# A change to a kernel

A Trainium2 kernel in raw Bass. Each change is traced through the code before it is run; then its result is given, and at the end why.

## The inputs

From the reference program:

~~~python
kernel_name = 'mk_flamingo_gated_d1_seqx_r4_8be621'
~~~

The reference program's inputs, by name, type and shape:

~~~text
x: float32 [16, 128, 512]
ctx_1024: float32 [16, 128, 256]
fside_BxSx2_0: float32 [16, 128, 2]
g_xattn: float32 [1]
g_ffn: float32 [1]
L0_xattn_Wq: float32 [512, 512]
L0_xattn_Wkv: float32 [256, 1024]
L0_xattn_Wout: float32 [512, 512]
L0_xattn_bout: float32 [512]
L0_ffn_gate_w: float32 [16, 512]
L0_ffn_w1: float32 [16, 704, 512]
L0_ffn_w2: float32 [16, 512, 352]
L0_ffn_shared_w1: float32 [1408, 512]
L0_ffn_shared_w2: float32 [512, 704]
~~~

## The kernel

This version passes the check below. Parts that the changes do not touch are left out, as marked.

~~~python
from contextlib import ExitStack
import concourse.bass as bass
from concourse import mybir
F32 = mybir.dt.float32
F32R = mybir.dt.float32r
I32 = mybir.dt.int32
U32 = mybir.dt.uint32
ALU = mybir.AluOpType
ACT = mybir.ActivationFunctionType
AX = mybir.AxisListType
P = 128
BATCHES = 16
D = 512
DC = D // P
# ... lines 15 to 20 left out
TOKENS = BATCHES * P
EXPERTS = 16
TOPK = 6
WIDTH = 352
WC = [(0, 128), (128, 128), (256, 96)]
SHARED = 2
BLOCK = 128
# ... lines 28 to 30 left out
BLOCKS = TOKENS * TOPK // BLOCK + EXPERTS
# ... lines 32 to 34 left out
ROW = D + EXPERTS
T_EXPERT, T_ROW, T_W1, T_W2, T_N = 0, 1, 2, 3, 4
# ... lines 37 to 73 left out
def need(eng, sem, value):
    if isinstance(value, int) and value <= 0:
        return
    eng.wait_ge(sem, value)
def waits_apart(eng, passed, *waits):
    for sem, v in waits:
        need(eng, sem, v)
    if any(not isinstance(v, int) for _, v in waits):
        eng.sem_inc(passed, 1)
class Chain:
    def __init__(self, eng, sem, per, block):
        self.eng, self.sem, self.per, self.base, self.k = eng, sem, per, block * per, 0
    def step(self, instruction):
        self.k += 1
        instruction.then_inc(self.sem, 1)
    def sync(self, passed=None, *others):
        if passed:
            waits_apart(self.eng, passed, (self.sem, self.base + self.k), *others)
        else:
            need(self.eng, self.sem, self.base + self.k)
    def end(self):
        assert self.k == self.per, (self.k, self.per)
def rounds(eng, blocks, depth, peeled, one_round):
    def place(r, k):
        return (r - k, (r - k) % 2, (r - k) // 2)
# ... lines 99 to 105 left out
def build(nc, x, ctx_t, pos, wq, wkv, wout, bout, gates, gate_w, w1, w2, cf, out):
# ... lines 107 to 111 left out
    with ExitStack() as whole:
        def sb(stack, name, shape, dt=F32):
            return stack.enter_context(nc.sbuf_tensor(name, shape, dt))
# ... lines 115 to 118 left out
        def sem(name):
            return whole.enter_context(nc.semaphore(name))
        bank = [whole.enter_context(nc.psum_tensor(f"bank{i}", [P, 512], F32)) for i in range(8)]
# ... lines 122 to 126 left out
        table = sb(whole, "table", [1, T_N * BLOCKS], I32)
# ... lines 128 to 134 left out
        w_hi_made, w1_made, w2_made = sem("w_hi_made"), sem("w1_made"), sem("w2_made")
# ... lines 136 to 143 left out
        def split_w1(pool, e):
# ... lines 145 to 150 left out
            for d in range(DC):
                pool.wait_ge(w_hi_made, 11 * e + 2 * d + 2)
                for half in range(2):
                    nc.gpsimd.tensor_tensor(w1_lo[d][half][:, s], w1_raw[:, d, halves[half]],
                                            w1_hi[d][half][:, s].bitcast(F32), ALU.subtract).then_inc(w1_made, 1)
        def split_w2(pool, e):
# ... lines 157 to 161 left out
            for c, (_, m) in enumerate(WC):
                nc.gpsimd.tensor_tensor(w2_lo[c][0:m, s], w2_raw[0:m, c, :], w2_hi[c][0:m, s].bitcast(F32),
                                        ALU.subtract).then_inc(w2_made, 1)
        def load_after_split(pool, e):
            pool.wait_ge(w1_made, 8 * e)
            pool.wait_ge(w2_made, 3 * e)
            load_w(nc.gpsimd, e)
        phase_a(nc, sb, sem, bank, const, ident, table, table_dram, table_p, table_in, ends_i, pad_at, pads_out,
                slots_all, y_step, tanh2, scattered, load_w, split_w1, split_w2, load_after_split, twice,
                x, ctx_t, pos, wq, wkv, wout, bout, gates, gate_w, cf, rows, x1_rows, x2_rows)
        phase_b(nc, sb, sem, bank, const, ident, table, table_in, ends_i, pad_at, pads_out, slots_all, y_step, tanh2,
                scattered, split_w1, split_w2, load_after_split, w1_hi, w1_lo, w2_hi, w2_lo, w1_made, w2_made, h_mm, y_mm,
                rows, y_rows, x1_rows, x2_rows, out)
def phase_a(nc, sb, sem, bank, const, ident, table, table_dram, table_p, table_in, ends_i, pad_at, pads_out,
            slots_all, y_step, tanh2, scattered, load_w, split_w1, split_w2, load_after_split, twice,
            x, ctx_t, pos, wq, wkv, wout, bout, gates, gate_w, cf, rows, x1_rows, x2_rows):
    with ExitStack() as st:
# ... lines 179 to 188 left out
        gate_hi = t("gate_hi", [P, DC, EXPERTS], F32R)
        gate_raw, gate_lo = twice(st, "gate_raw", "gate_lo", [P, DC, EXPERTS])
# ... lines 191 to 226 left out
        row = two("row", [P, ROW])
        x2_hi, x2_lo = t("x2_hi", [P, DC, P], F32R), t("x2_lo", [P, DC, P], F32R)
        gmax, gneg, gsum, grec = (t(n, [P, 1]) for n in ("gmax", "gneg", "gsum", "grec"))
        gexp, prob = t("gexp", [P, EXPERTS]), t("prob", [P, EXPERTS])
# ... lines 231 to 244 left out
        w_hi_done, w_lo_done = sem("w_hi_done"), sem("w_lo_done")
# ... lines 246 to 255 left out
        score_mm, shifted, exp_done, prob_mm, prob_done, pv_mm = (
            sem(n) for n in ("score_mm", "shifted", "exp_done", "prob_mm", "prob_done", "pv_mm"))
# ... lines 258 to 260 left out
        var2, rstd2_done, row_done, x2_mm, x2_hi_done, x2_lo_done, gate_mm = (
            sem(n) for n in ("var2", "rstd2_done", "row_done", "x2_mm", "x2_hi_done", "x2_lo_done", "gate_mm"))
# ... lines 263 to 282 stand in the diff
        def earlier(at, u, back):
            return (at(ATTEND), u - back) if u >= back else (at(TAIL), u - back + GROUPS)
        @block.sync
        def _(sp):
# ... lines 287 to 292 left out
            def first_pads(experts):
                for e in experts:
                    first = sp.value_load(pad_at[0:1, e:e + 1], min_val=e * CAP, max_val=e * CAP + TOKENS)
                    sp.dma_start(rows[bass.ds(first, P), :], pad_zeros).then_inc(pads_out[0], 16)
            def one_round(at):
                if at(LOAD):
                    b, j, n = at(LOAD)
                    waits_apart(sp, passed_sp, (xn_done, b - 1))
                    waits_apart(sp, passed_sp, (c_lo_done, b))
                    if not (isinstance(b, int) and b == 0):
                        sp.dma_start(x_sb[j][:], x[b]).then_inc(x_in[j], 16)
                    sp.dma_start(c_raw[:], ctx_t[b]).then_inc(c_in, 16)
                    if isinstance(b, int) and b == 0:
# ... lines 306 to 312 left out
                if at(PLACE):
                    b, j, n = at(PLACE)
                    waits_apart(sp, passed_sp, (x1_done, b + 1))
                    sp.dma_start(x1_rows[b], x1[:]).then_inc(x1_out, 16)
                    waits_apart(sp, passed_sp, (row_done, b + 1))
                    sp.dma_start(x2_rows[b], row[j][:, 0:D]).then_inc(x2_out[j], 16)
                    if isinstance(b, int) and b == BATCHES - 1:
# ... lines 320 to 323 left out
                        sp.dma_start(table_dram, table_p[0:BLOCKS, :]).then_inc(table_out, 16)
                        first_pads(range(2, 4))
                        sp.wait_ge(table_out, 16)
                        sp.dma_start(table[:], table_dram.rearrange("(a g) c -> a (g c)", a=1)).then_inc(table_in, 16)
            rounds(sp, BATCHES, DEPTH, PEELED, one_round)
            sp.wait_ge(x1_out, BATCHES * 16)
            for j in range(2):
                sp.wait_ge(x2_out[j], BATCHES // 2 * 16)
        @block.gpsimd
        def _(pool):
            g = nc.gpsimd
            for j in range(2):
                g.memset(v_one[j][:], 1.0).then_inc(ones_done, 1)
                g.memset(row[j][:], 0.0).then_inc(init_done, 1)
# ... lines 338 to 347 left out
            def rsqrt(stat, y, chain_sem, done, b):
                ch = Chain(pool, chain_sem, 2 + 3 * NEWTON, b)
# ... lines 350 to 367 left out
            def scatter(b, j, n):
                waits_apart(pool, passed_p, (slot_done, b + 1), (wrow_done, b + 1))
# ... lines 370 to 378 left out
            def one_round(at):
# ... lines 380 to 387 left out
                if at(LOAD):
                    b, j, n = at(LOAD)
                    waits_apart(pool, passed_p, (var1, b + 1), (xn_done, b))
                    rsqrt(mean1, rstd1, newton1, rstd1_done, b)
                if at(TAIL):
                    b, j, n = at(TAIL)
                    waits_apart(pool, passed_p, (var2, b + 1), (row_done, b))
                    rsqrt(mean2, rstd2, newton2, rstd2_done, b)
                if at(PLACE):
                    if isinstance(at(PLACE)[0], int) and at(PLACE)[0] == BATCHES - 1:
                        pool.wait_ge(pv_mm, GROUPS * BATCHES)
# ... lines 399 to 404 left out
        def _(act):
# ... lines 406 to 410 left out
            def split_weights(name):
                lo, hi = parts[name]
                act.wait_ge(w_in[name], 16)
                a.activation(w_hi[:, lo:hi], w_raw[:, lo:hi], ACT.Copy).then_inc(w_hi_done, 1)
            def first_work(u):
                if u == 0:
                    split_weights("kv")
                if u == 1:
                    split_weights("o")
                    a.activation(gate_hi[:], gate_raw[:], ACT.Copy).then_inc(w_hi_done, 1)
            def attend(at, u):
                if at(ATTEND):
                    b = at(ATTEND)[0]
                    act.wait_ge(shifted, b * GROUPS + u + 1)
                    a.activation(soft[u % 2][:], soft[u % 2][:], ACT.Exp, scale=SCALE).then_inc(exp_done, 1)
                of, v = earlier(at, u, 1)
                if of:
# ... lines 428 to 430 left out
                    a.activation(soft_t[v % 2][:].rearrange("p c n -> p (c n)"), bank[4 + v % 2][:], ACT.Copy)\
                        .then_inc(prob_done, 1)
            def one_round(at):
                for u in range(GROUPS):
                    if at(PROJECT) and u == 0:
                        b = at(PROJECT)[0]
                        act.wait_ge(xt_mm, b + 1)
# ... lines 438 to 449 stand in the diff
                        need(act, o_mm, b)
                        a.activation(at_hi[:].rearrange("p c n -> p (c n)"), bank[1][:], ACT.Copy)\
                            .then_inc(at_hi_done, 1)
                    if at(PROJECT) and u == 5:
# ... lines 454 to 456 left out
                        a.activation(q_t[j][:].rearrange("p c n -> p (c n)"), bank[0][:], ACT.Copy)\
                            .then_inc(qt_done, 1)
                    if at(PROJECT) and u == 7:
# ... lines 460 to 462 left out
                        k4 = bank[0][:].rearrange("p (c n) -> p c n", c=DC)
                        a.activation(k_t[j][:, :, 0, :], k4, ACT.Copy, scale=const[:, C_EVEN:C_EVEN + 1])\
                            .then_inc(kt_done, 1)
                        a.activation(k_t[j][:, :, 1, :], k4, ACT.Copy, scale=const[:, C_ODD:C_ODD + 1])\
                            .then_inc(kt_done, 1)
                    attend(at, u)
                    if at(ATTEND) and u == 5:
                        b = at(ATTEND)[0]
                        act.wait_ge(pv_mm, b * GROUPS + 4)
                        need(act, o_mm, b)
                        a.activation(ot[0][:].rearrange("p c n -> p (c n)"), bank[6][:], ACT.Copy)\
                            .then_inc(ot_done[0], 1)
                    if at(TAIL) and u == 1:
                        b = at(TAIL)[0]
                        act.wait_ge(pv_mm, (b + 1) * GROUPS)
                        need(act, o_mm, b)
                        a.activation(ot[1][:].rearrange("p c n -> p (c n)"), bank[7][:], ACT.Copy)\
                            .then_inc(ot_done[1], 1)
                    if at(PROJECT) and isinstance(at(PROJECT)[0], int) and at(PROJECT)[0] == 0:
                        first_work(u)
                    if at(PROJECT):
                        b, j, n = at(PROJECT)
                        if u == 3:
# ... lines 486 to 488 left out
                            a.activation(v_one[j][:, :, 0:HD], bank[0][:].rearrange("p (h d) -> p h d", h=HEADS),
                                         ACT.Copy).then_inc(v_done, 1)
                    if at(LOAD) and isinstance(at(LOAD)[0], int) and at(LOAD)[0] == 0 and u == 5:
                        split_weights("q")
                    if at(LOAD) and u == 4:
                        b, j, n = at(LOAD)
                        act.wait_ge(c_in, 16 * (b + 1))
# ... lines 496 to 507 stand in the diff
            def three(dst, lhs, rhs, chunks, lhs_at, rhs_at):
                n = 0
                for c in range(chunks):
                    for l, r in ((0, 0), (0, 1), (1, 0)):
                        last = nc.tensor.matmul(dst, lhs_at(lhs[l], c), rhs_at(rhs[r], c),
                                                start=(n == 0), stop=(n == 3 * chunks - 1))
                        n += 1
                return last
            def four_transposes(dst, src):
                for c in range(DC):
                    last = nc.tensor.transpose(dst[:, c * P:(c + 1) * P], src[:, c * P:(c + 1) * P], ident)
                return last
            xt, ct, at_parts, x2 = (xt_hi, xt_lo), (c_hi, c_lo), (at_hi, at_lo), (x2_hi, x2_lo)
            pe.wait_ge(small_in, 16 * 5)
            pe.wait_ge(ones_done, 2)
            def scores(at, u):
                if at(ATTEND):
                    b, j, n = at(ATTEND)
# ... lines 526 to 530 left out
                    for c in range(2):
                        ch = 2 * (u // 4) + c
                        last = nc.tensor.matmul(bank[2 + u % 2][:, c * 2 * P:(c + 1) * 2 * P],
# ... lines 534 to 537 left out
            def probs(at, u):
                of, v = earlier(at, u, 1)
                if of:
# ... lines 541 to 543 left out
                    for h in range(4):
                        last = nc.tensor.transpose(bank[4 + v % 2][:, h * P:(h + 1) * P], soft[v % 2][:, h, :], ident)
                    last.then_inc(prob_mm, 1)
            def values(at, u):
                of, v = earlier(at, u, 2)
                if of:
                    b, j, n = of
                    pe.wait_ge(prob_done, b * GROUPS + v + 1)
                    if v == 0:
                        need(pe, half_read, b)
                        if isinstance(b, int) and b == 0:
# ... lines 555 to 560 stand in the diff
                        last = nc.tensor.matmul(bank[6 + v // 4][32 * i:32 * i + HD + 1, (v % 4) * P:(v % 4 + 1) * P],
                                                v_one[j][:, h, :], soft_t[v % 2][:, i, :], start=True, stop=True)
                    last.then_inc(pv_mm, 1)
            def project(u, b, j, n):
                if u == 0:
                    pe.wait_ge(xn_done, b + 1)
                    need(pe, kt_done, 2 * b)
                    four_transposes(bank[0], xn).then_inc(xt_mm, 1)
                if u == 1:
                    if isinstance(b, int) and b == 0:
                        pe.wait_ge(w_lo_done, 1)
                    pe.wait_ge(xt_lo_done, b + 1)
                    three(bank[0][:], xt, q_w, DC, lambda t, c: t[:, c, :], lambda w, c: w[:, c, :]).then_inc(q_mm, 1)
                if u == 2:
                    if isinstance(b, int) and b == 0:
                        pe.wait_ge(w_lo_done, 2)
                    pe.wait_ge(c_lo_done, b + 1)
                    pe.wait_ge(q_rot, 2 * (b + 1))
                    three(bank[0][:], ct, kv_w, CC, lambda t, c: t[:, c, :], lambda w, c: w[:, c, 0:D])\
                        .then_inc(k_mm, 1)
                if u == 3:
                    pe.wait_ge(k_rot, 2 * (b + 1))
                    three(bank[0][:], ct, kv_w, CC, lambda t, c: t[:, c, :], lambda w, c: w[:, c, D:2 * D])\
                        .then_inc(v_mm, 1)
                if u == 4:
                    pe.wait_ge(q_rope_done, b + 1)
                    pe.wait_ge(v_done, b + 1)
                    four_transposes(bank[0], q_rope).then_inc(qt_mm, 1)
                if u == 6:
                    pe.wait_ge(k_rope_done, b + 1)
                    pe.wait_ge(qt_done, b + 1)
# ... lines 592 to 604 stand in the diff
                    pe.wait_ge(w_lo_done, 3)
# ... lines 606 to 624 stand in the diff
                need(pe, slot_done, b)
                nc.tensor.matmul(rank_cols, const[:, C_UP:C_UP + P], mask[:], start=True, stop=False)
                nc.tensor.matmul(rank_cols, const[:, C_ONE:C_ONE + P], seen[:], start=False, stop=True)\
                    .then_inc(rank_mm, 1)
            def count():
                pe.wait_ge(seen_done, BATCHES)
                nc.tensor.matmul(rank_cols, const[:, C_ONE:C_ONE + P], seen[:], start=True, stop=True)\
                    .then_inc(count_mm, 1)
# ... lines 633 to 640 stand in the diff
                        transpose_values(*at(TAIL))
                    if u == 3:
                        probs(at, u)
                    if at(PROJECT):
                        project(u, *at(PROJECT))
                    if u != 3:
                        probs(at, u)
# ... lines 648 to 660 stand in the diff
        def _(dve):
            v = nc.vector
            def first_angles():
                dve.wait_ge(small_in, 16 * 5)
                for p in range(2):
                    o = ang[:, 0, :, 4 * p:4 * p + 4]
                    v.tensor_tensor(o, pos_in[:, :, p:p + 1].to_broadcast([P, BATCHES, 4]),
                                    const[:, None, C_FREQ:C_FREQ + 4].to_broadcast([P, BATCHES, 4]), ALU.mult)\
# ... lines 669 to 681 left out
            def split_weights(n, name):
                lo, hi = parts[name]
                dve.wait_ge(w_hi_done, n + 1)
                v.tensor_tensor(w_lo[:, lo:hi], w_raw[:, lo:hi], w_hi[:, lo:hi].bitcast(F32), ALU.subtract)\
                    .then_inc(w_lo_done, 1)
            def first_work(at, u):
# ... lines 688 to 694 left out
                if at(PROJECT) and at(PROJECT)[0] == 0:
# ... lines 696 to 698 left out
                    if u == 2:
                        for k in range(2):
                            v.memset(bank[6 + k][:], 0.0).then_inc(psum_zeros, 1)
                if at(PROJECT) and at(PROJECT)[0] == 1:
                    if u == 2:
                        split_weights(2, "o")
                        dve.wait_ge(w_hi_done, 4)
                        v.tensor_tensor(gate_lo[:], gate_raw[:], gate_hi[:].bitcast(F32), ALU.subtract)\
                            .then_inc(w_lo_done, 1)
# ... lines 708 to 714 left out
            def load(u, b, j, n):
                if u == 2:
                    dve.wait_ge(x_in[j], 16 * (n + 1))
                    v.bn_stats(stats[:], x_sb[j][:]).then_inc(stats1_done, 1)
                    waits_apart(dve, passed_v, (stats1_done, b + 1), (xn_done, b))
# ... lines 720 to 753 left out
            def normalised_row(b, j, n):
# ... lines 755 to 758 left out
                v.tensor_scalar(row[j][:, 0:D], x1[:], mean2[:, 0:1], rstd2[:, 0:1], ALU.subtract, ALU.mult)\
                    .then_inc(row_done, 1)
            def tail(u, b, j, n, ch):
                if u in (0, 2):
# ... lines 763 to 768 left out
                    for c in range(2):
                        src, scale = (w.rearrange("p (v a c e) -> p v a c e", v=4, a=2, c=2)[:, :, c]
                                      for w in (bank[6 + k][:], rsum[:, 16 * k:16 * k + 16]))
# ... lines 772 to 778 left out
                if u == 3:
                    dve.wait_ge(at_hi_done, b + 1)
                    need(dve, o_mm, b)
                    v.tensor_tensor(at_lo[:].rearrange("p c n -> p (c n)"), bank[1][:],
                                    at_hi[:].rearrange("p c n -> p (c n)").bitcast(F32), ALU.subtract)\
                        .then_inc(at_lo_done, 1)
                if u == 4:
                    dve.wait_ge(o_mm, b + 1)
                    ch.step(v.tensor_tensor(proj, bank[1][:], bout_b[:], ALU.add))
# ... lines 788 to 791 left out
                                           op0=ALU.mult, op1=ALU.add).then_inc(x1_done, 1)
                    dve.wait_ge(x1_done, b + 1)
# ... lines 794 to 810 stand in the diff
                    ch.step(v.tensor_scalar(prob[:], gexp[:], grec[:, 0:1], None, ALU.mult))
                    ch.sync(passed_v)
# ... lines 813 to 822 left out
                    v.tensor_reduce(mask[:], pick[:].rearrange("p k e -> p e k"), AX.X, ALU.add).then_inc(mask_done, 1)
                    dve.wait_ge(mask_done, b + 1)
# ... lines 825 to 832 stand in the diff
                ch.step(v.tensor_tensor(slot_e[:], rank_cols, const[:, C_CAP:C_CAP + EXPERTS],
                                        ALU.add))
                v.tensor_tensor(seen[:], seen[:], mask[:], ALU.add).then_inc(seen_done, 1)
                ch.sync()
                ch.step(v.tensor_tensor(pick_slot[:], pick[:], slot_e[:, None, :].to_broadcast([P, TOPK, EXPERTS]),
                                        ALU.mult))
                ch.sync()
                ch.step(v.tensor_reduce(slot_f[:, 0:TOPK], pick_slot[:], AX.X, ALU.add))
                ch.sync()
                need(dve, scattered[j], 16 * TOPK * n)
                v.tensor_copy(slots[j][:], slot_f[:]).then_inc(slot_done, 1)
                v.tensor_copy(slots_all[:, bass.ds(b * 8, 8)], slot_f[:]).then_inc(slots_kept, 1)
                ch.end()
            def block_table():
# ... lines 847 to 852 left out
                link(v.tensor_copy(cnt[:], rank_cols))
# ... lines 854 to 877 left out
                link(v.tensor_copy(table_p[:, T_EXPERT:T_EXPERT + 1], tb[:, 6:7]))
                link(v.tensor_tensor(past_end[:], past[:], const[:, C_TURN:C_TURN + EXPERTS], ALU.mult))
                link(v.tensor_reduce(tb[:, 7:8], past_end[:, 0:EXPERTS - 1], AX.X, ALU.add))
                link(v.tensor_scalar(table_p[:, T_W1:T_W1 + 1], tb[:, 7:8], float(WIDTH), None, ALU.mult))
                v.tensor_scalar(table_p[:, T_W2:T_W2 + 1], tb[:, 7:8], float(D), None, ALU.mult)\
# ... lines 883 to 892 stand in the diff
                    if at(TAIL) and u == 2:
# ... lines 894 to 906 stand in the diff
                        first_work(at, u)
            rounds(dve, BATCHES, DEPTH, PEELED, one_round)
def phase_b(nc, sb, sem, bank, const, ident, table, table_in, ends_i, pad_at, pads_out, slots_all, y_step, tanh2,
            scattered, split_w1, split_w2, load_after_split, w1_hi, w1_lo, w2_hi, w2_lo, w1_made, w2_made, h_mm, y_mm,
            rows, y_rows, x1_rows, x2_rows, out):
    with ExitStack() as st:
# ... lines 913 to 916 left out
        x_hi, x_lo = two("x_hi", [P, DC, P], F32R), two("x_lo", [P, DC, P], F32R)
        row_w = two("row_w", [P, 1])
        silu, act = two("silu", [P, WIDTH]), two("act", [P, 3 * P])
        a_hi, a_lo = two("a_hi", [P, 3, P], F32R), two("a_lo", [P, 3, P], F32R)
        y = two("y", [P, D])
        x1_t, gath = two("x1_t", [P, D]), two("gath", [P, TOPK, D])
        tree, comb, o_t = sb(st, "tree", [P, 3, D]), two("comb", [P, D]), two("o_t", [P, D])
        past, y_slots = sb(st, "past_ce", [P, BATCHES * 8]), sb(st, "y_slots", [P, BATCHES * 8], U32)
# ... lines 925 to 930 left out
        x_mm, x_hi_done, x_lo_done, meta_done = (sem(n) for n in ("x_mm", "xe_hi_done", "xe_lo_done", "meta_done"))
        silu_done, act_done, a_mm, a_hi_done, a_lo_done, y_done = (
# ... lines 933 to 939 stand in the diff
        def steps(eng, one_step):
            def static(i):
# ... lines 942 to 951 left out
        def tile_of(i):
            return i if i < BLOCKS else BLOCKS + (i - BLOCKS) // SHARED
        def starts_tile(i, d):
            return i is None or (0 <= i + d < STEPS and (i + d < BLOCKS or (i + d - BLOCKS) % SHARED == 0))
        def ends_tile(i, d):
            return i is None or (0 <= i + d < STEPS and (i + d < BLOCKS or (i + d - BLOCKS) % SHARED == SHARED - 1))
        def live(i, d):
            return i is None or 0 <= i + d < STEPS
        def routed(i, d):
            return i is None or i + d < BLOCKS
# ... lines 962 to 967 left out
        def _(sp):
            def pads(experts):
                for e in experts:
                    first = sp.value_load(pad_at[0:1, e:e + 1], min_val=e * CAP, max_val=e * CAP + TOKENS)
                    sp.dma_start(rows[bass.ds(first, P), :], pad_row[:]).then_inc(pads_out[e // 4], 16)
            def first_row(g):
                return sp.value_load(table[0:1, bass.ds(g * T_N + T_ROW, 1)], min_val=0, max_val=ROWS - BLOCK)
            def load(t, j, n):
                if isinstance(t, int) and t >= BLOCKS:
                    sp.wait_ge(x_mm, t - 1)
                    sp.dma_start(xr[j][:, 0:D], x2_rows[t - BLOCKS]).then_inc(x_in[j], 16)
                    return
                first = first_row(t)
                waits_apart(sp, passed, (x_mm, t - 1), (meta_done, t - 1))
                sp.dma_start(xr[j][:], rows[bass.ds(first, P), :]).then_inc(x_in[j], 16)
            def store(t, j, n):
                waits_apart(sp, passed, (y_done, t + 1))
# ... lines 985 to 989 left out
            for k in range(2):
                sp.wait_ge(scattered[k], 16 * TOPK * BATCHES // 2)
# ... lines 992 to 999 left out
            def one_step(i, at):
# ... lines 1001 to 1015 left out
                if i is not None and i - 3 >= BLOCKS and ends_tile(i, -2):
                    b = tile_of(i - 2) - BLOCKS
                    sp.wait_ge(y_done, BLOCKS + b + 1)
                    sp.dma_start(out[b], o_t[b % 2][:]).then_inc(o_out[b % 2], 16)
            steps(sp, one_step)
            for j in range(2):
                sp.wait_ge(o_out[j], 16 * BATCHES // 2)
        @block.gpsimd
        def _(pool):
# ... lines 1025 to 1036 left out
            for e in range(2, EXPERTS + SHARED):
# ... lines 1038 to 1041 left out
                waits_apart(pool, passed_pool, (h_mm, last))
                split_w1(pool, e)
                waits_apart(pool, passed_pool, (y_mm, last))
# ... lines 1045 to 1048 left out
            for j in range(2):
                pool.wait_ge(y_out[j], 16 * BLOCKS // 2)
# ... lines 1051 to 1057 left out
        def _(act_e):
            a = nc.scalar
            def y_out_of_psum(t, j, n):
                act_e.wait_ge(y_mm, t + 1)
                need(act_e, y_out[j], 16 * n)
                a.activation(y[j][:], y_bank[:], ACT.Copy).then_inc(y_done, 1)
            def x_high(t, j, n, before):
                act_e.wait_ge(x_mm, t + 1)
                need(act_e, h_mm, before)
                a.activation(x_hi[j][:].rearrange("p c n -> p (c n)"), x_bank[:], ACT.Copy).then_inc(x_hi_done, 1)
# ... lines 1068 to 1072 left out
            def gate(g, j, n):
                act_e.wait_ge(h_mm, g + 1)
                need(act_e, act_done, g - 1)
                a.activation(silu[j][:], g_bank[:, 0:WIDTH], ACT.Silu).then_inc(silu_done, 1)
            def one_step(i, at):
                if live(i, -2) and routed(i, -2):
# ... lines 1079 to 1081 left out
                if starts_tile(i, 1):
                    t, j, n = tile(i, at, 1)
                    if not isinstance(t, int) or t - 1 < BLOCKS:
                        before = t - 1
                    else:
                        before = BLOCKS + SHARED * (t - 1 - BLOCKS)
                    x_high(t, j, n, before)
                if live(i, -1):
                    a_high(*at(-1))
                if live(i, 0):
                    gate(*at(0))
            steps(act_e, one_step)
        @block.tensor
        def _(pe):
            def transpose_x(t, j, n):
                pe.wait_ge(x_in[j], 16 * (n + 1))
                need(pe, x_lo_done, t)
# ... lines 1099 to 1125 stand in the diff
                need(pe, a_lo_done, g)
                for c in range(3):
                    last = nc.tensor.transpose(a_bank[:, c * P:(c + 1) * P], act[j][:, c * P:(c + 1) * P], ident)
                last.then_inc(a_mm, 1)
            def down(i, at):
# ... lines 1131 to 1149 stand in the diff
                    for k, (l, w) in enumerate(((a_hi, w2_hi), (a_hi, w2_lo), (a_lo, w2_hi))):
# ... lines 1151 to 1176 stand in the diff
                dve.wait_ge(x_hi_done, t + 1)
                v.tensor_tensor(x_lo[j][:].rearrange("p c n -> p (c n)"), x_bank[:],
                                x_hi[j][:].rearrange("p c n -> p (c n)").bitcast(F32), ALU.subtract)\
# ... lines 1180 to 1184 left out
                    .then_inc(a_lo_done, 1)
            def gated(i, at):
# ... lines 1187 to 1193 stand in the diff
                                       op0=ALU.mult, op1=ALU.mult).then_inc(act_done, 1)
            def combine(b):
# ... lines 1196 to 1204 left out
            def finish(b):
                j = b % 2
                dve.wait_ge(y_mm, BLOCKS + SHARED * (b + 1))
# ... lines 1208 to 1212 left out
            def one_step(i, at):
                if i is not None and i - 3 >= BLOCKS and ends_tile(i, -2):
                    finish(tile_of(i - 2) - BLOCKS)
# ... lines 1216 to 1267 left out
~~~

## The check

Each version is built for the chip and then run in the instruction-level simulator with its race detector on. The run must end, and the outputs must be finite and agree with the reference within bounds. A version can fail by a data race, a semaphore race, a deadlock, NaN or inf, wrong values, a read of memory that it has not written, or a refusal by the build. The simulator fills memory that was never written with NaN and refuses most reads of bytes that still belong to an earlier tile.

## Change 1, to the kernel above

~~~diff
--- before.py
+++ after.py
@@ -263,20 +263,20 @@
         gneg_done, gexp_done, mask_done, rank_mm, slot_done, wrow_done = (
             sem(n) for n in ("gneg_done", "gexp_done", "mask_done", "rank_mm", "slot_done", "wrow_done"))
         slots_kept = sem("slots_kept")
-        chain_tail, chain_place, rope_q_chain, rope_k_chain = (
-            sem(n) for n in ("chain_tail", "chain_place", "rope_q_chain", "rope_k_chain"))
+        chain_tail, chain_gate, chain_place, rope_q_chain, rope_k_chain = (
+            sem(n) for n in ("chain_tail", "chain_gate", "chain_place", "rope_q_chain", "rope_k_chain"))
         stats1_done, smax_done = sem("stats1_done"), sem("smax_done")
         res_in, seen_done = sem("res_in"), sem("seen_done")
         count_mm, table_chain, table_done, table_out, pad_init, pads_done = (
             sem(n) for n in ("count_mm", "table_chain", "table_done", "table_out", "pad_init", "pads_done"))
         x2_out = [sem(f"x2_out{j}") for j in range(2)]
-        gate_cols, rank_cols = bank[6][:, 480:480 + EXPERTS], bank[7][:, 480:480 + EXPERTS]
+        gate_cols, rank_cols = bank[1][:, 0:EXPERTS], bank[7][:, 480:480 + EXPERTS]
         neg_half, vpos, newt = t("neg_half", [P, 1]), t("vpos", [P, 1]), t("newt", [P, 1])
         newton1, newton2 = sem("newton1"), sem("newton2")
         passed_v, passed_p, passed_sp = sem("passed_v"), sem("passed_p"), sem("passed_sp")
         ot_done, half_read = [sem(f"ot_done{k}") for k in range(2)], sem("half_read")
         ot_mm, psum_zeros = sem("ot_mm"), sem("psum_zeros")
-        TAIL_STEPS = 13
+        TAIL_STEPS, GATE_STEPS = 6, 7
         block = st.enter_context(nc.Block())
         LOAD, PROJECT, ATTEND, TAIL, PLACE = range(5)
         DEPTH, PEELED = 5, 6
@@ -438,12 +438,6 @@
                         need(act, q_mm, b)
                         a.activation(xt_hi[:].rearrange("p c n -> p (c n)"), bank[0][:], ACT.Copy)\
                             .then_inc(xt_hi_done, 1)
-                    if at(TAIL) and u == 5:
-                        b = at(TAIL)[0]
-                        act.wait_ge(x2_mm, b + 1)
-                        need(act, gate_mm, b)
-                        a.activation(x2_hi[:].rearrange("p c n -> p (c n)"), bank[1][:], ACT.Copy)\
-                            .then_inc(x2_hi_done, 1)
                     if at(TAIL) and u == 3:
                         b = at(TAIL)[0]
                         act.wait_ge(at_mm, b + 1)
@@ -496,12 +490,17 @@
                         need(act, v_mm, b)
                         need(act, c_lo_done, b)
                         a.activation(c_hi[:], c_raw[:], ACT.Copy).then_inc(c_hi_done, 1)
-                    if at(TAIL):
-                        b, j, n = at(TAIL)
-                        if u == 6:
-                            act.wait_ge(gneg_done, b + 1)
-                            a.activation(gexp[:], gate_cols, ACT.Exp, bias=gneg[:, 0:1],
-                                         accum_out=gsum[:, 0:1]).then_inc(gexp_done, 1)
+                    if at(TAIL) and u == 7:
+                        b = at(TAIL)[0]
+                        act.wait_ge(x2_mm, b + 1)
+                        need(act, gate_mm, b)
+                        a.activation(x2_hi[:].rearrange("p c n -> p (c n)"), bank[1][:], ACT.Copy)\
+                            .then_inc(x2_hi_done, 1)
+                    if at(PLACE) and u == 2:
+                        b = at(PLACE)[0]
+                        act.wait_ge(gneg_done, b + 1)
+                        a.activation(gexp[:], gate_cols, ACT.Exp, bias=gneg[:, 0:1],
+                                     accum_out=gsum[:, 0:1]).then_inc(gexp_done, 1)
             rounds(act, BATCHES, DEPTH, PEELED, one_round)
         @block.tensor
         def _(pe):
@@ -555,6 +554,7 @@
                             pe.wait_ge(psum_zeros, 2)
                     if v == 4:
                         need(pe, attn_done, b)
+                    if v == 7:
                         need(pe, slot_done, b - 1)
                     for i in range(4):
                         h = (2 * (v // 4) + i // 2) * 8 + (v % 4) * 2 + i % 2
@@ -592,13 +592,12 @@
                     four_transposes(bank[0], k_rope).then_inc(kt_mm, 1)
             def tail(u, b, j, n):
                 if u in (0, 2):
-                    if u == 0:
-                        need(pe, gexp_done, b)
                     pe.wait_ge(ot_done[u // 2], b + 1)
                     four_transposes(bank[6 + u // 2], ot[u // 2][:].rearrange("p c n -> p (c n)")).then_inc(ot_mm, 1)
             def transpose_values(b, j, n):
                 pe.wait_ge(attn_done, b + 1)
                 need(pe, x2_lo_done, b)
+                need(pe, gexp_done, b)
                 four_transposes(bank[1], attn[:].rearrange("p h d -> p (h d)")).then_inc(at_mm, 1)
             def project_out(b, j, n):
                 if isinstance(b, int) and b == 0:
@@ -606,19 +605,15 @@
                 pe.wait_ge(at_lo_done, b + 1)
                 three(bank[1][:], at_parts, o_w, DC, lambda t, c: t[:, c, :], lambda w, c: w[:, c, :])\
                     .then_inc(o_mm, 1)
-            def tail_end(at, u, b, j, n):
-                if u == 5:
-                    pe.wait_ge(row_done, b + 1)
-                    four_transposes(bank[1], row[j]).then_inc(x2_mm, 1)
-                if u == 6:
-                    pe.wait_ge(x2_lo_done, b + 1)
-                    if at(ATTEND):
-                        pe.wait_ge(ot_done[0], at(ATTEND)[0] + 1)
-                    if isinstance(b, int) and b == 0:
-                        pe.wait_ge(w_lo_done, 4)
-                    need(pe, gexp_done, b)
-                    three(gate_cols, x2, (gate_hi, gate_lo), DC, lambda t, c: t[:, c, :], lambda w, c: w[:, c, :])\
-                        .then_inc(gate_mm, 1)
+            def transpose_row(b, j, n):
+                pe.wait_ge(row_done, b + 1)
+                four_transposes(bank[1], row[j]).then_inc(x2_mm, 1)
+            def gate_logits(b, j, n):
+                pe.wait_ge(x2_lo_done, b + 1)
+                if isinstance(b, int) and b == 0:
+                    pe.wait_ge(w_lo_done, 4)
+                three(gate_cols, x2, (gate_hi, gate_lo), DC, lambda t, c: t[:, c, :], lambda w, c: w[:, c, :])\
+                    .then_inc(gate_mm, 1)
             def rank(b):
                 pe.wait_ge(mask_done, b + 1)
                 need(pe, seen_done, b)
@@ -633,8 +628,6 @@
             def one_round(at):
                 for u in range(GROUPS):
                     scores(at, u)
-                    if at(PLACE) and at(TAIL) and u == 4:
-                        rank(at(PLACE)[0])
                     if at(TAIL) and u == 2:
                         tail(u, *at(TAIL))
                     if at(TAIL) and u == 3:
@@ -648,13 +641,16 @@
                     if at(TAIL):
                         if u == 0:
                             tail(u, *at(TAIL))
-                        tail_end(at, u, *at(TAIL))
-                        if u == 7 and not at(ATTEND):
-                            rank(at(TAIL)[0])
+                        if u == 7:
+                            transpose_row(*at(TAIL))
+                    if at(PLACE) and u == 1:
+                        gate_logits(*at(PLACE))
+                    if at(PLACE) and u == 6:
+                        rank(at(PLACE)[0])
                     values(at, u)
                     if at(TAIL) and u == 3:
                         project_out(*at(TAIL))
-                    if at(PLACE) and u == 4 and isinstance(at(PLACE)[0], int) and at(PLACE)[0] == BATCHES - 1:
+                    if at(PLACE) and u == 7 and isinstance(at(PLACE)[0], int) and at(PLACE)[0] == BATCHES - 1:
                         count()
             rounds(pe, BATCHES, DEPTH, PEELED, one_round)
         @block.vector
@@ -794,17 +790,19 @@
                     ch.step(v.bn_stats(stats2[:], x1[:]))
                     ch.sync(passed_v)
                     v.bn_aggr(mean2[:], stats2[:]).then_inc(var2, 1)
-                if u == 5:
+                    ch.end()
+            def gate(u, b, j, n, ch):
+                if u == 0:
                     dve.wait_ge(x2_hi_done, b + 1)
                     v.tensor_tensor(x2_lo[:].rearrange("p c n -> p (c n)"), bank[1][:],
                                     x2_hi[:].rearrange("p c n -> p (c n)").bitcast(F32), ALU.subtract)\
                         .then_inc(x2_lo_done, 1)
-                if u == 6:
+                if u == 1:
                     dve.wait_ge(gate_mm, b + 1)
                     ch.step(v.tensor_reduce(gmax[:], gate_cols, AX.X, ALU.max))
                     ch.sync()
                     v.tensor_scalar(gneg[:], gmax[:], -1.0, None, ALU.mult).then_inc(gneg_done, 1)
-                if u == 7:
+                if u == 5:
                     dve.wait_ge(gexp_done, b + 1)
                     ch.step(v.reciprocal(grec[:], gsum[:]))
                     ch.sync()
@@ -825,8 +823,6 @@
                     v.scalar_tensor_tensor(out=row[j][:, ROW_W:ROW_W + EXPERTS], in0=prob[:], scalar=tanh2[:, 1:2],
                                            in1=mask[:], op0=ALU.mult, op1=ALU.mult).then_inc(wrow_done, 1)
                     ch.end()
-                    if isinstance(b, int) and b == BATCHES - 1:
-                        place(b, j, n)
             def place(b, j, n):
                 ch = Chain(dve, chain_place, 3, b)
                 dve.wait_ge(rank_mm, b + 1)
@@ -883,10 +879,11 @@
                     .then_inc(table_done, 1)
             def one_round(at):
                 ch = Chain(dve, chain_tail, TAIL_STEPS, at(TAIL)[0]) if at(TAIL) else None
+                gate_ch = Chain(dve, chain_gate, GATE_STEPS, at(PLACE)[0]) if at(PLACE) else None
                 for u in range(GROUPS):
                     if at(TAIL) and u in (3, 4):
                         tail(u, *at(TAIL), ch)
-                    if at(TAIL) and u == 5:
+                    if at(TAIL) and u == 6:
                         normalised_row(*at(TAIL))
                     if at(ATTEND):
                         attend(u, *at(ATTEND))
@@ -894,13 +891,14 @@
                         tail(u, *at(TAIL), ch)
                     if at(PROJECT):
                         project(u, *at(PROJECT))
-                    if at(PLACE):
-                        if u == 4 and not at(TAIL):
+                    if at(TAIL) and u == 0:
+                        tail(u, *at(TAIL), ch)
+                    if at(PLACE) and u in (0, 1, 5):
+                        gate(u, *at(PLACE), gate_ch)
+                    if at(PLACE) and u == 7:
+                        place(*at(PLACE))
+                        if isinstance(at(PLACE)[0], int) and at(PLACE)[0] == BATCHES - 1:
                             block_table()
-                    if at(TAIL) and u not in (2, 3, 4):
-                        tail(u, *at(TAIL), ch)
-                    if at(PLACE) and at(TAIL) and u == 4:
-                        place(*at(PLACE))
                     if at(LOAD):
                         load(u, *at(LOAD))
                     if all(at(k) is None or isinstance(at(k)[0], int) for k in (LOAD, PROJECT)):
@@ -933,7 +931,7 @@
             sem(n) for n in ("silu_done", "act_done", "a_mm", "a_hi_done", "a_lo_done", "y_done"))
         pad_zero, act_zero, tree_chain, comb_done = sem("pad_zero"), sem("act_zero"), sem("tree_chain"), sem("comb_done")
         slot_chain = sem("slot_chain")
-        passed, passed_pool = sem("passed"), sem("passed_pool")
+        passed, passed_pool, passed_dve = sem("passed"), sem("passed_pool"), sem("passed_dve")
         x_bank, g_bank, u_bank, a_bank, y_bank = bank[0:5]
         block = st.enter_context(nc.Block())
         LOOP_FROM, LOOP_TO = 4, BLOCKS - 4
@@ -1099,27 +1097,32 @@
                 for c in range(DC):
                     last = nc.tensor.transpose(x_bank[:, c * P:(c + 1) * P], xr[j][:, c * P:(c + 1) * P], ident)
                 last.then_inc(x_mm, 1)
-            def w1_at(i, at):
+            w1_reg, w2_reg = pe.alloc_register("w1_columns"), pe.alloc_register("w2_columns")
+            def next_w1(i, at):
                 if live(i, 0) and routed(i, 0):
-                    g = at(0)[0]
-                    e = pe.value_load(table[0:1, bass.ds(g * T_N + T_EXPERT, 1)], min_val=0, max_val=EXPERTS - 1)
-                    off = pe.value_load(table[0:1, bass.ds(g * T_N + T_W1, 1)], min_val=0, max_val=WIDTH)
-                    return 8 * (e + 1), bass.ds(off, WIDTH)
-                if live(i, 0):
-                    s = (i - BLOCKS) % SHARED
-                    return 8 * (EXPERTS + s + 1), slice(s * WIDTH, (s + 1) * WIDTH)
-            def up(i, at, ready, cols):
+                    pe.reg_load(w1_reg, table[0:1, bass.ds(at(0)[0] * T_N + T_W1, 1)])
+            def next_w2(i, at):
+                if live(i, -1) and routed(i, -1):
+                    pe.reg_load(w2_reg, table[0:1, bass.ds(at(-1)[0] * T_N + T_W2, 1)])
+            def up(i, at):
                 g, j, n = at(0)
                 t, jt, nt = tile(i, at, 0)
+                if routed(i, 0):
+                    cols = bass.ds(pe.snap(w1_reg, min_val=0, max_val=WIDTH), WIDTH)
+                else:
+                    s = (i - BLOCKS) % SHARED
+                    cols = slice(s * WIDTH, (s + 1) * WIDTH)
+                    pe.wait_ge(w1_made, 8 * (EXPERTS + s + 1))
                 pe.wait_ge(x_lo_done, t + 1)
                 need(pe, act_done, g)
-                pe.wait_ge(w1_made, ready)
                 for d in range(DC):
                     for xx, w in ((x_hi, w1_hi), (x_hi, w1_lo), (x_lo, w1_hi)):
                         for half, to in enumerate((g_bank, u_bank)):
                             last = nc.tensor.matmul(to[:, 0:WIDTH], xx[jt][:, d, :], w[d][half][:, cols],
                                                     start=(d == 0 and xx is x_hi and w is w1_hi),
                                                     stop=(d == DC - 1 and xx is x_lo))
+                    if d == 1:
+                        next_w2(i, at)
                 last.then_inc(h_mm, 1)
             def transpose_act(g, j, n):
                 pe.wait_ge(act_done, g + 1)
@@ -1131,19 +1134,14 @@
                 g, j, n = at(-2)
                 t, jt, nt = tile(i, at, -2)
                 if routed(i, -2):
-                    off = pe.value_load(table[0:1, bass.ds(g * T_N + T_W2, 1)], min_val=0, max_val=D)
-                    e = pe.value_load(table[0:1, bass.ds(g * T_N + T_EXPERT, 1)], min_val=0, max_val=EXPERTS - 1)
-                    ready = 3 * (e + 1)
-                    cols = bass.ds(off, D)
+                    cols = bass.ds(pe.snap(w2_reg, min_val=0, max_val=D), D)
                     first = final = True
                 else:
                     s = (i - 2 - BLOCKS) % SHARED
-                    ready = 3 * (EXPERTS + s + 1)
                     cols = slice(s * D, (s + 1) * D)
+                    pe.wait_ge(w2_made, 3 * (EXPERTS + s + 1))
                     first, final = s == 0, s == SHARED - 1
-                w1_block = w1_at(i, at)
                 pe.wait_ge(a_lo_done, g + 1)
-                pe.wait_ge(w2_made, ready)
                 if first:
                     need(pe, y_done, t)
                 for c, (_, m) in enumerate(WC):
@@ -1151,26 +1149,30 @@
                         last = nc.tensor.matmul(y_bank[:], l[j][0:m, c, :], w[c][0:m, cols],
                                                 start=(first and c == 0 and k == 0),
                                                 stop=(final and c == 2 and k == 2))
+                    if c == 0:
+                        next_w1(i, at)
                 last.then_inc(y_mm, 1)
-                return w1_block
             pe.wait_ge(table_in, 16)
             def one_step(i, at):
                 if i == 0:
                     transpose_x(0, 0, 0)
-                w1_block = down(i, at) if live(i, -2) else w1_at(i, at)
+                if live(i, -2):
+                    down(i, at)
+                else:
+                    next_w1(i, at)
                 if starts_tile(i, 1):
                     transpose_x(*tile(i, at, 1))
                 if live(i, -1):
                     transpose_act(*at(-1))
                 if live(i, 0):
-                    up(i, at, *w1_block)
+                    up(i, at)
             steps(pe, one_step)
         @block.vector
         def _(dve):
             v = nc.vector
             def meta(t, j, n):
                 e = dve.value_load(table[0:1, bass.ds(t * T_N + T_EXPERT, 1)], min_val=0, max_val=EXPERTS - 1)
-                need(dve, act_done, t - 1)
+                waits_apart(dve, passed_dve, (act_done, t - 1), (w1_made, 8 * (e + 1)))
                 dve.wait_ge(x_in[j], 16 * (n + 1))
                 v.tensor_copy(row_w[j][:], xr[j][:, bass.ds(e + ROW_W, 1)]).then_inc(meta_done, 1)
             def x_low(t, j, n):
@@ -1187,7 +1189,8 @@
                 g, j, n = at(0)
                 scale = row_w[j][:, 0:1] if routed(i, 0) else tanh2[:, 1:2]
                 if routed(i, 0):
-                    dve.wait_ge(meta_done, g + 1)
+                    e = dve.value_load(table[0:1, bass.ds(g * T_N + T_EXPERT, 1)], min_val=0, max_val=EXPERTS - 1)
+                    waits_apart(dve, passed_dve, (w2_made, 3 * (e + 1)), (meta_done, g + 1))
                 dve.wait_ge(silu_done, g + 1)
                 need(dve, a_mm, g - 1)
                 v.scalar_tensor_tensor(out=act[j][:, 0:WIDTH], in0=silu[j][:], scalar=scale, in1=u_bank[:, 0:WIDTH],
~~~

### Trace

1. Hunks in order.
 - Semaphores: `chain_gate` is added. `gate_cols` moves from `bank[6][:, 480:496]` to `bank[1][:, 0:16]`, and 13 tail steps become 6 + 7.
 - ACT: `x2_hi` moves to TAIL u=7 and the gate `Exp` to PLACE u=2.
 - PE `values`: `need(pe, slot_done, b - 1)` moves from v=4 to v=7.
 - PE tail: `gexp_done` is now waited on in `transpose_values`. `transpose_row` runs at TAIL u=7, `gate_logits` at PLACE u=1, `rank` at PLACE u=6, `count` at PLACE u=7.
 - DVE: `normalised_row` at u=6, `gate` at PLACE u=0, 1, 5, `place` and `block_table` at PLACE u=7.
 - Phase B: PE uses `w1_reg` and `w2_reg`. The `w1_made` and `w2_made` waits for routed blocks go to DVE `meta` and `gated`, with `passed_dve`.

2. Bank 1 for batch b. Does the 16-column gate result collide with the other users of bank 1? `transpose_row` waits `row_done, b + 1`, which follows DVE's read of `bank[1]` into `proj`. ACT copies to `x2_hi` after `x2_mm`, and DVE subtracts after `x2_hi_done`. `gate_logits` waits `x2_lo_done, b + 1`, so both readers are finished. DVE reduces after `gate_mm`, and ACT exponentiates after `gneg_done`. The next writer is `transpose_values` for batch b+1, at u=3 of the same round, which waits `gexp_done` at b+1. Bank 1 is serial, and its first use (b=0) waits `w_lo_done, 4` for `gate_lo`.

3. Chains. `tail` runs u=0, 2, 3, 4 and now ends at u=4. `gate` runs u=0, 1, 5 in the next round. The old total of 13 equals 6 + 7. Some steps are left out, but the printed ones (two at u=4, then `gmax`, `grec`, `prob`) fit that split.

4. Is there a cycle inside a round with TAIL=b, PLACE=b-1? DVE `gate` u=0 needs ACT's u=7 of the previous round, which needs PE's `transpose_row`, which needs DVE's `normalised_row` at u=6. All of these are earlier. PE `gate_logits` u=1 needs DVE u=0; ACT `Exp` u=2 needs DVE u=1; PE `rank` u=6 needs `mask_done` from DVE u=5; DVE `place` u=7 needs `rank_mm`. Each points backwards. At the last batch, PE `count` waits `seen_done` = 16, incremented by `place(15)`, and `block_table` then follows on DVE. No cycle.

5. `rank_cols` is still `bank[7][:, 480:496]`. Which values write bank 7? `bank[6 + v // 4]` with columns `(v % 4) * P`: v=4 takes 0:128, v=5 takes 128:256, v=6 takes 256:384, v=7 takes 384:512. Only v=7 covers 480:496. v=7 of batch b runs at u=1 of the round TAIL=b, where `slot_done >= b - 1` means `place(b-2)` of the previous round is done. For bytes the new wait is enough. `rank` itself starts after `transpose_values` waited `attn_done`, so DVE's reads of the transposed `ot` in bank 7 are over as well.

6. Does the same move hold for the bank as a whole? Middle round: ATTEND=5, TAIL=4, PLACE=3. PE at u=6 issues `rank(3)` into bank 7, then `values` v=4 of batch 5 into bank 7. PE at u=7 issues scores, probs, `transpose_row` and `values` v=5 into bank 7, columns 128:256, with i=0..3 starting at partitions 0, 32, 64, 96. The waits on v=5 are `prob_done` at 5·8+6 = 46 and nothing from `place`.

7. DVE at u=7 runs `attend(7)`, then `place(3)`: it waits `rank_mm` = 4 and issues `ch.step(v.tensor_tensor(slot_e[:], rank_cols, ...))`, a read of bank 7 over its partitions. `slot_done` = 4 comes only at the end of `place`. Before the change v=4 of batch 5 waited `slot_done` 4, so every bank 7 value write of that batch lay behind this read. After it, v=5 and then v=6 do not.

8. Could another line order v=5 against the read? If `attend(7)` waits on the u=7 scores (its lines are left out), that puts v=4 before the read, since PE matmuls complete in order, but v=5 is issued after those scores. `transpose_row` waits `row_done` 5, incremented at DVE u=6, before `place`. `prob_done` 46 comes from ACT copying bank 5 and does not follow `place`. v=6 runs at u=0 of the next round, and its printed waits do not name `slot_done` either. The first printed wait that does is v=7. So PE writing bank 7 and DVE reading bank 7 are unordered in one set of quadrants, at different columns.

9. What does that mean for the chip? The Trainium skill's PSUM page states that TensorE writing and VectorE reading one bank and quadrant at the same time raise a collision even at disjoint columns, and that guards must be by bank and quadrant, not by address. The first occurrence is the first round with both PLACE and ATTEND: PLACE=0, ATTEND=2. In the last rounds ATTEND is absent and the conflict vanishes, `count` included.

10. Phase B registers. `w2_reg` for block i-1 is loaded in `up(i)` after d=1, and `down` at step i+1 uses `at(-2)`, which is block i-1. `w1_reg` is loaded in `down` or in the `else` arm before `up`. The matching indices hold at i=0 (the else arm), in the middle, and at the first shared step, where `routed(i, 0)` is false.

11. Are the weights still ready? `gated(g)` waits `w2_made`, and `down(g)` waits `a_lo_done, g + 1`, which follows `act_done`, so w2 is closed. For w1, `up` waits `x_lo_done, t + 1`; this orders it only if `meta(t)` precedes `x_low(t)` on DVE, and that order is left out. With 12288 assignments over 16 experts, about six blocks each, `h_mm` and `y_mm` of expert e-2 are long past when DVE waits, so no deadlock appears.

12. Weighing. Byte ordering, chains and registers hold. The exposed place is DVE's `slot_e` read of bank 7 against PE's v=5 value matmul, no longer behind `slot_done`. A detector that counts bank conflicts should report it; one that compares only bytes would let the version through. The forecast is a PSUM bank conflict, with real doubt.

Verdict before the run: it fails with a data race (chance of passing: 47 in 100).

### Result

The version failed with a data race.

~~~text
PsumBankConflict: PSUM bank conflict (core 0): DVE READ(bank7) and the earlier PE WRITE(bank7) both use PSUM bank 7, partitions 0-31, and nothing orders them: the earlier instruction is PE instruction #439 and engine DVE is only synchronized with PE instructions through #430.
Prior Instruction I-2359 :  PE Matmult wait:S[prob_done]>=22 out=[dt.float32@bank7_set+128:[[512, 17], [1, 128]]] in=[dt.float32@soft_t1_set:[[512, 128], [1, 128]], dt.float32@v_one0_set+306:[[544, 128], [1, 17]]] start_tensor_calc=True stop_tensor_calc=True tile_size=(128, 32) tile_position=(0, 0) 
Current Instruction I-3877 : DVE TensorTensor wait:S[rank_mm]>=1 out=[dt.float32@slot_e_set:[[16, 128], [1, 16]]] in=[dt.float32@bank7_set+480:[[512, 128], [1, 16]], dt.float32@const_set+400:[[716, 128], [1, 16]]] op=AluOpType.add  update:S[chain_place]++1
~~~

## Trying a fix

Steps 6 to 8 found this fault. DVE's `slot_e` read, waiting `rank_mm` >= 1, is `place(0)`; PE #439 at bank7+128, waiting `prob_done` >= 22, is v=5 of batch 2. Sync through #430 fits the u=7 scores, so v=4 is ordered. `slot_done` must be waited on at v=5.

~~~diff
--- before.py
+++ after.py
@@ -555,5 +555,5 @@
                     if v == 4:
                         need(pe, attn_done, b)
-                    if v == 7:
+                    if v == 5:
                         need(pe, slot_done, b - 1)
                     for i in range(4):
~~~

With the wait at v=5, `place(b - 2)` has read bank 7 before v=5, v=6 or v=7 writes it, while v=4 likely stays ordered by the scores wait in `attend(7)`. Waiting at v=4 would risk a cycle through those scores; at v=5 they and `rank` are already issued. The remaining risk is left-out waits of DVE at u=7, or a hidden fault in phase B, where `meta` now orders the weights. Chance of passing: 82 in 100.

The patched version passed the check.

The pass confirms that `slot_done` at v=5 closes the conflict and leaves no cycle in the simulator; the patched version was not run on a chip. It cures the fault and gives up the overlap of v=5 and v=6 with `place`. That v=4 is ordered rests on left-out lines of `attend`. The forecast's "`meta` now orders the weights" holds for `w1_made`; `w2_made` is waited on in `gated`.

## Why change 1 failed

The rule is the Trainium skill's, from its PSUM page: TensorE and VectorE must be kept apart by bank and quadrant, also where their columns differ. Before the change, `need(pe, slot_done, b - 1)` stood at `v == 4`, so every bank 7 value write of batch b came after `place(b - 2)`.

A chip could be harmed: the skill reports `PSUM_COLLISION` and wrong data for readers, if the two overlap in time (not run).

The trace in hindsight. The forecast was right, and steps 6 to 9 decided it. One clause is false: step 2 ends by saying that bank 1's first use waits `w_lo_done, 4`, but that wait stands in `gate_logits`, and `transpose_values` writes bank 1 before it without that wait. The forecast does not rest on this clause. The result settles step 12's doubt whether the detector counts bank conflicts at disjoint columns, and step 8's whether some other line orders v=5. The pass of the patched version agrees with step 8 that v=4 was already ordered before the read. Step 3 rests on left-out chain steps, step 8 on the left-out lines of `attend`, and step 11 on the left-out order of `meta` and `x_low` and on a guessed spread of tokens over experts.

To carry over. When a PE wait is moved later because only the later matmul overlaps the bytes that a DVE or ACT access uses, recheck every earlier matmul into the same PSUM bank and quadrant against that access.
